# A change to a kernel

A Trainium2 kernel in Tile for eight cores. Each change is traced through the code before it is run; then its result is given, and at the end why.

## The inputs

From the reference program:

~~~python
kernel_name = 'mk_conv_preact_d2_conv_nchw1024_r2_dc38d5'
_drawn_inputs = setup_float32
def setup_float32(seed: int=0):
    np.random.seed(seed)
    _w = jnp.asarray
    def _rec_inputs():
        import jax
        import jax.numpy as jnp
        _gk = jax.random.key(0)
        x = -0.000125 + 0.9999 * jax.random.normal(jax.random.fold_in(_gk, 1), (8, 512, 32, 32), jnp.float32)
        return x
    x = _rec_inputs()
    def _L0_conv_setup():
        import jax, jax.numpy as jnp
        import numpy as np
        CS = 5
        PAD = CS // 2
        EPS = 1e-12
        key = jax.random.key(0)
        k1, k2, k3 = jax.random.split(key, 3)
        B, C, H, W = (8, 512, 32, 32)
        OC, INC = (512, C + CS * CS)
        feature = jax.random.normal(k1, (B, C, H, W), dtype=jnp.float32)
        conv_w = jax.random.normal(k2, (OC, INC), dtype=jnp.float32) * 0.02
        conv_b = jax.random.normal(k3, (OC,), dtype=jnp.float32) * 0.02
        return {'feature': feature, 'conv_w': conv_w, 'conv_b': conv_b}
    _L0_conv_all = _L0_conv_setup()
    _L0_conv_in = {k: v for k, v in _L0_conv_all.items() if k in ('conv_w', 'conv_b')}
    del _L0_conv_all
    def _L1_conv_setup():
        import jax, jax.numpy as jnp
        import numpy as np
        K = 5
        PAD = K // 2
        EPS = 1e-12
        key = jax.random.key(0)
        k1, k2, k3 = jax.random.split(key, 3)
        b, c, h, w = (8, 512, 32, 32)
        out_ch = 512
        feature = jax.random.normal(k1, (b, c, h, w), dtype=jnp.float32)
        conv_w = jax.random.normal(k2, (out_ch, c + K * K), dtype=jnp.float32) * 0.02
        conv_b = jax.random.normal(k3, (out_ch,), dtype=jnp.float32) * 0.02
        return {'feature': feature, 'conv_w': conv_w, 'conv_b': conv_b}
    _L1_conv_all = _L1_conv_setup()
    _L1_conv_in = {k: v for k, v in _L1_conv_all.items() if k in ('conv_w', 'conv_b')}
    del _L1_conv_all
    return {'x': x, 'L0_conv_conv_w': _L0_conv_in['conv_w'], 'L0_conv_conv_b': _L0_conv_in['conv_b'], 'L1_conv_conv_w': _L1_conv_in['conv_w'], 'L1_conv_conv_b': _L1_conv_in['conv_b']}
def setup_float32(seed=0):
    import zlib
    import numpy as np
    out = dict(_drawn_inputs(seed))
    spreads = {}
    factors = {'L0_conv_conv_b': 4.569, 'L1_conv_conv_b': 4.788}
    for name, (base, spread) in spreads.items():
        noise = np.random.default_rng([zlib.crc32(name.encode()), seed]).standard_normal(out[name].shape)
        drawn = base * np.exp(spread * noise) if base else spread * noise
        out[name] = jnp.asarray(drawn.astype(out[name].dtype))
    for name, factor in factors.items():
        out[name] = (out[name] * factor).astype(out[name].dtype)
    return out
def setup_inputs():
    return {k: jnp.asarray(v).astype(jnp.bfloat16) for k, v in setup_float32(0).items()}
~~~

## The kernel

This version passes the check below. Lines that stand in the diff are not repeated here, as marked.

~~~python
import numpy as np
import ml_dtypes
import concourse.bass as bass
from concourse import mybir
from concourse.libnrt import (
    PhysicalAddress,
    get_dma_mask_from_physical,
    logical_to_physical_core_id,
)
F32 = mybir.dt.float32
# ... lines 11 to 20 stand in the diff
N = R * 32
O_BAND, O_C, O_PM = 0, 32, 32 + 1000
N_CONST = 32 + 1125
def make_consts():
    a = np.zeros((128, N_CONST), np.float32)
    q = np.arange(128)
    qr, qc = q // 32, q % 32
    a[:, O_BAND:O_BAND + 32] = np.abs(qc[:, None] - np.arange(32)[None, :]) <= 2
    for pcm in range(5):
        for dr in range(5):
            for qcm in range(5):
                m = pcm * 25 + dr * 5 + qcm
                for s in range(8):
                    a[:, O_C + s * 125 + m] = (qr - (s - 2) == dr - 2) & (qc % 5 == qcm)
                a[:, O_PM + m] = qc % 5 == pcm
    return a.astype(ml_dtypes.bfloat16)
def make_consts32():
    a = np.zeros((128, 144), np.float32)
    q = np.arange(128)
    for g in range(8):
        a[q // 16 == g, g] = 1 / 32.0
        a[q // 16 == g, 8 + g] = 1 / 32.0 / N
        a[g, 16:144] = q // 16 == g
        a[32 + g, 16:144] = q // 16 == g
    return a
def make_edges():
    q = np.arange(128)
    band = (np.abs((q % 32)[:, None] - np.arange(32)[None, :]) <= 2).astype(np.float32)
    a = np.stack([np.concatenate([band, band], 1)] * 2)
# ... lines 50 to 55 stand in the diff
    cst_d = nc.inline_tensor(make_consts(), name="cst_tbl")
    c32_d = nc.inline_tensor(make_consts32(), name="c32_tbl")
    edg_d = nc.inline_tensor(make_edges(), name="edg_tbl")
    id_d = nc.inline_tensor(np.eye(128).astype(ml_dtypes.bfloat16), name="id_tbl")
    with (
        tc.tile_pool(name="const", bufs=1) as cp,
        tc.tile_pool(name="work", bufs=1) as wp,
        tc.psum_pool(name="ps_m", bufs=1) as ps_m,
        tc.psum_pool(name="ps_g", bufs=3) as ps_g,
# ... lines 65 to 144 stand in the diff
        sems = list(cc.sems)
        def arm_info(arm):
            rank = arm.logical % 8
            base = arm.logical - rank
            node = arm.node_id_4
            phys = [logical_to_physical_core_id(base + r, node, trn_type="TRN2") for r in range(8)]
            pas = [PhysicalAddress.from_phys(p, node_id=node) for p in phys]
            def send(dst_rank, dst, src, sem):
                cc.remote_dma(
                    dst, src, remote_sem=sem, pid=pas[dst_rank].pnc, routing_id=pas[dst_rank].rid,
                    dma_engine_mask=get_dma_mask_from_physical(phys[rank], phys[dst_rank]),
                )
# ... lines 157 to 365 stand in the diff
~~~

## The check

Each version is built for the chip and then run in the instruction-level simulator with its race detector on. The run must end, and the outputs must be finite and agree with the reference within bounds. A version can fail by a data race, a semaphore race, a deadlock, NaN or inf, wrong values, a read of memory that it has not written, or a refusal by the build. The simulator fills memory that was never written with NaN and refuses most reads of bytes that still belong to an earlier tile. Tile gives a tile its slot at its first write; tiles of one tag take their slots in the order in which the code first writes them, while other ready work may be reordered; a deadlock over slots is found when the kernel is built.

## Change 1, to the kernel above

~~~diff
--- before.py
+++ after.py
@@ -11,10 +11,11 @@
 BF16 = mybir.dt.bfloat16
 ALU = mybir.AluOpType
 AF = mybir.ActivationFunctionType
-POOL = mybir.EngineType.Pool
-SP = mybir.EngineType.SP
+ENG = mybir.EngineType
+POOL = ENG.Pool
+SP = ENG.SP
 def input_shard_spec():
-    return {"x": (("core_a", "core_b"), None, None, None)}
+    return {"x": (("core_a", "core_b"), None, "hbm", None)}
 R = 16
 S = R + 4
 NB = S // 4
@@ -50,6 +51,71 @@
     a[0, :64, 0:32] = 0
     a[1, 64:, 32:64] = 0
     return a.astype(ml_dtypes.bfloat16)
+class Plan:
+    def __init__(self, bufs):
+        self.bufs = bufs
+        self.tasks = []
+        self.by_name = {}
+    def at(self, name, t):
+        self.by_name[name] = dict(name=name, end=t, eng="")
+    def add(self, name, eng, cost, deps, fn, prio, alloc=None, reads=(), tail=0):
+        t = dict(name=name, eng=eng, cost=cost, deps=list(deps), fn=fn, prio=prio,
+                 alloc=alloc, reads=list(reads), tail=tail, seq=len(self.tasks), end=None)
+        self.tasks.append(t)
+        assert name not in self.by_name, name
+        self.by_name[name] = t
+    def latency(self, a, b):
+        if a == b:
+            return 0 if a == "PE" else 130
+        return 210 if a == "PE" else 160 if a else 0
+    def order(self):
+        readers = {}
+        for t in self.tasks:
+            for k in t["reads"]:
+                readers.setdefault(k, []).append(t)
+        owners = {p: [] for p in self.bufs}
+        free_at = {}
+        todo = list(self.tasks)
+        done = []
+        while todo:
+            cand = {}
+            for t in todo:
+                s = free_at.get(t["eng"], 0)
+                ok = True
+                for d in t["deps"]:
+                    e = self.by_name[d]
+                    if e["end"] is None:
+                        ok = False
+                        break
+                    s = max(s, e["end"] + self.latency(e["eng"], t["eng"]))
+                if ok and t["alloc"]:
+                    pool, _ = t["alloc"]
+                    own = owners[pool]
+                    if len(own) >= self.bufs[pool]:
+                        for r in readers[own[-self.bufs[pool]]]:
+                            if r["end"] is None:
+                                ok = False
+                                break
+                            s = max(s, r["end"] + self.latency(r["eng"], t["eng"]))
+                if ok:
+                    cand.setdefault(t["eng"], []).append((s, t))
+            assert cand, [t["name"] for t in todo]
+            best = None
+            for eng, c in cand.items():
+                s0 = min(s for s, _ in c)
+                s, t = min(((s, t) for s, t in c if s <= s0 + 30), key=lambda x: (x[1]["prio"], x[1]["seq"]))
+                if best is None or s < best[0]:
+                    best = (s, t)
+            s, t = best
+            t["start"] = s
+            free_at[t["eng"]] = s + t["cost"]
+            t["end"] = s + t["cost"] + t["tail"]
+            if t["alloc"]:
+                owners[t["alloc"][0]].append(t["alloc"][1])
+            todo.remove(t)
+            done.append(t)
+        done.sort(key=lambda t: (t["start"], t["seq"]))
+        return done
 def kernel(tc, ins, outs):
     nc = tc.nc
     out = outs[0]
@@ -65,80 +131,53 @@
         tc.psum_pool(name="ps_s", bufs=1) as ps_s,
         tc.psum_pool(name="ps_z", bufs=3) as ps_z,
     ):
-        gath = wp.tile([128, 2, 4, 8, N], BF16, name="gath")
-        x0 = [wp.tile([128, 4, S * 32], BF16, name=f"x0_{i}") for i in range(2)]
-        x1 = [wp.tile([128, S, 4, 32], BF16, name=f"x1_{i}") for i in range(2)]
-        sr = [[wp.tile([40, 8], F32, name=f"sr{l}{i}") for i in range(2)] for l in range(2)]
-        epst = cp.tile([128, 1], F32, name="epst")
-        nc.vector.memset(epst[:], 1e-5)
+        def work(shape, dt, name):
+            return wp.tile(shape, dt, name=name)
+        gath = work([128, 2, 4, 8, N], BF16, "gath")
+        x0 = [work([128, 4, S * 32], BF16, f"x0_{i}") for i in range(2)]
+        x1 = [work([128, S, 4, 32], BF16, f"x1_{i}") for i in range(2)]
+        pk = [work([128, 2, 4, 64], BF16, f"pk_{i}") for i in range(2)]
+        rx = [work([128, 4, 64], BF16, f"rx_{i}") for i in range(2)]
+        sr = [[work([40, 8], F32, f"sr{l}{i}") for i in range(2)] for l in range(2)]
         warm = cp.tile([128, 1], F32, name="warm")
-        nc.scalar.activation(warm[:], epst[:], AF.Sqrt)
+        c32 = cp.tile([128, 144], F32, name="c32")
+        cst = cp.tile([128, N_CONST], BF16, name="cst")
+        edg = cp.tile([128, 64], BF16, name="edg")
+        idt = cp.tile([128, 128], BF16, name="idt")
+        wn = [cp.tile([128, 4, 537], BF16, name=f"wn{l}") for l in range(2)]
+        wt = [cp.tile([128, 4, 512], BF16, name=f"wt{l}") for l in range(2)]
+        we = [cp.tile([128, 4, 5, 5, 5], BF16, name=f"we{l}") for l in range(2)]
+        wv = [cp.tile([126, 512], BF16, name=f"wv{l}") for l in range(2)]
+        ident = idt[:]
+        nc.scalar.dma_start(out=c32[:], in_=c32_d[:, :])
+        for l in range(2):
+            nc.scalar.dma_start(out=wv[l][125:126, :], in_=ins[f"L{l}_conv_conv_b"][None, :])
+        xv = ins["x"].rearrange("b (k p) h w -> b p k (h w)", p=128)
+        def load_x(i):
+            for k in range(4):
+                nc.sync.dma_start(out=x0[i][:, k, 64:64 + N], in_=xv[i, :, k])
+        def load_w(l):
+            src = ins[f"L{l}_conv_conv_w"].rearrange("(t p) i -> p t i", p=128)
+            for t in range(4):
+                nc.sync.dma_start(out=wn[l][:, t], in_=src[:, t])
+        load_x(0)
+        nc.sync.dma_start(out=idt[:], in_=id_d[:, :])
+        load_w(0)
+        load_x(1)
+        nc.sync.dma_start(out=cst[:], in_=cst_d[:, :])
+        par = nc.sync.partition_id() % 2
+        nc.sync.dma_start(out=edg[:], in_=edg_d[bass.ds(par, 1)].rearrange("a p c -> p (a c)"))
+        load_w(1)
+        nc.vector.memset(warm[:], 1.0)
+        nc.scalar.activation(warm[:], warm[:], AF.Square)
         for i in range(2):
             nc.vector.memset(x1[i][:, 0:2], 0.0)
             nc.vector.memset(x1[i][:, S - 2:S], 0.0)
             for l in range(2):
                 nc.vector.memset(sr[l][i][:], 0.0)
-        wn = []
-        def load_w(l):
-            w = cp.tile([128, 4, 537], BF16, name=f"wn{l}")
-            wv_ = ins[f"L{l}_conv_conv_w"].rearrange("(t p) i -> p t i", p=128)
-            for t in range(4):
-                nc.sync.dma_start(out=w[:, t], in_=wv_[:, t])
-            wn.append(w)
-        c32 = cp.tile([128, 144], F32, name="c32")
-        nc.scalar.dma_start(out=c32[:], in_=c32_d[:, :])
-        xv = ins["x"].rearrange("b (k p) h w -> b p k (h w)", p=128)
-        cst = cp.tile([128, N_CONST], BF16, name="cst")
-        edg = cp.tile([128, 64], BF16, name="edg")
-        idt = cp.tile([128, 128], BF16, name="idt")
-        pid = nc.sync.partition_id()
-        par = pid % 2
-        def load_x(i):
-            for k in range(4):
-                nc.sync.dma_start(
-                    out=x0[i][:, k, 64:64 + N], in_=xv[i, :, k, bass.ds(par * 512, 512)]
-                )
-        def load_x_halo(i):
-            nc.sync.dma_start(out=x0[i][:, :, 0:64], in_=xv[i, :, :, bass.ds(par * 448, 64)])
-            nc.sync.dma_start(out=x0[i][:, :, 64 + N:128 + N], in_=xv[i, :, :, 512:576])
-        load_x(0)
-        load_x_halo(0)
-        nc.sync.dma_start(out=idt[:], in_=id_d[:, :])
-        load_w(0)
-        load_x(1)
-        load_x_halo(1)
-        nc.sync.dma_start(out=cst[:], in_=cst_d[:, :])
-        nc.sync.dma_start(out=edg[:], in_=edg_d[bass.ds(par, 1)].rearrange("a p c -> p (a c)"))
-        load_w(1)
-        ident = idt[:]
-        wts, wvs = [], []
-        def prep_weights(l):
-            wt = cp.tile([128, 4, 512], BF16, name=f"wt{l}")
-            for k in range(4):
-                pt = ps_z.tile([128, 512], BF16, name="z", tag="z")
-                for o in range(4):
-                    nc.tensor.transpose(pt[:, o * 128:(o + 1) * 128], wn[l][:, o, k * 128:(k + 1) * 128], ident)
-                (nc.scalar.copy if k % 2 else nc.vector.tensor_copy)(wt[:, k, :], pt[:])
-            we = cp.tile([128, 4, 5, 5, 5], BF16, name=f"we{l}")
-            wsrc = wn[l][:, :, 512:537].rearrange("p t (c d) -> p t d c", d=5)
-            for pcm in range(5):
-                c0 = (2 - pcm) % 5
-                nc.gpsimd.tensor_copy(we[:, :, pcm, :, 0:5 - c0], wsrc[:, :, :, c0:5])
-                if c0:
-                    nc.gpsimd.tensor_copy(we[:, :, pcm, :, 5 - c0:5], wsrc[:, :, :, 0:c0])
-            pv = ps_z.tile([128, 512], BF16, name="z", tag="z")
-            for o in range(4):
-                nc.tensor.transpose(
-                    pv[:125, o * 128:(o + 1) * 128], we[:, o].rearrange("p a b c -> p (a b c)"), ident
-                )
-            wv = cp.tile([126, 512], BF16, name=f"wv{l}")
-            nc.scalar.copy(wv[:125, :], pv[:125, :])
-            nc.scalar.dma_start(out=wv[125:126, :], in_=ins[f"L{l}_conv_conv_b"][None, :])
-            wts.append(wt)
-            wvs.append(wv)
         cc_cm = tc.collective(
             replica_groups=[list(range(8))],
-            shared_outs=[gath[:]] + [t[:] for t in x1] + [t[:] for p in sr for t in p],
+            shared_outs=[gath[:]] + [t[:] for t in x1 + rx] + [t[:] for p in sr for t in p],
             sems=16,
         )
         cc = cc_cm.__enter__()
@@ -157,209 +196,292 @@
             def ninc(src_rank, dst_rank):
                 return bin(get_dma_mask_from_physical(phys[src_rank], phys[dst_rank])).count("1")
             return rank, send, ninc
+        def rows(ap):
+            return ap.rearrange("p (r c) -> p r c", c=32)
         def own(l, i, k):
-            if l == 0:
-                return x0[i][:, k, 64:64 + N].rearrange("p (r c) -> p r c", c=32)
-            return x1[i][:, 2:2 + R, k, :]
+            return rows(x0[i][:, k, 64:64 + N]) if l == 0 else x1[i][:, 2:2 + R, k, :]
         def full(l, i, k):
-            if l == 0:
-                return x0[i][:, k, :].rearrange("p (r c) -> p r c", c=32)
-            return x1[i][:, :, k, :]
-        mvs = {}
-        def mv_tile(l, i):
-            if (l, i) not in mvs:
-                mvs[l, i] = wp.tile([128, 4, 2], F32, name=f"mv{l}{i}")
-            return mvs[l, i]
-        def local_stats(i):
-            st = wp.tile([128, 4, 6], F32, name=f"st{i}")
-            mv = mv_tile(0, i)
+            return rows(x0[i][:, k, :]) if l == 0 else x1[i][:, :, k, :]
+        P = Plan({"m": 1, "g": 3, "s": 1, "z": 3})
+        pools = {"m": ps_m, "g": ps_g, "s": ps_s, "z": ps_z}
+        V, A, G = nc.vector, nc.scalar, nc.gpsimd
+        ps = {}
+        def psum(pool, key, dt=F32):
+            ps[key] = pools[pool].tile([128, 512], dt, name=pool, tag=pool)
+            return ps[key]
+        base = {(0, 0): 0, (0, 1): 100, (1, 0): 200, (1, 1): 300}
+        for i, t0 in ((0, 2300), (1, 5900)):
+            for k in range(4):
+                P.at(f"x{i}{k}", t0 + 400 * k)
+        P.at("c32", 2600)
+        P.at("idt", 4000)
+        P.at("cst", 8600)
+        P.at("edg", 9000)
+        for l, t0 in ((0, 4500), (1, 9400)):
+            for t in range(4):
+                P.at(f"w{l}{t}", t0 + 400 * t)
+        def prep_weights(l, pr):
+            src = wn[l][:, :, 512:537].rearrange("p t (c d) -> p t d c", d=5)
+            all_w = [f"w{l}{t}" for t in range(4)]
+            exp = []
+            for pcm in range(5):
+                c0 = (2 - pcm) % 5
+                for a, b in ((0, 5 - c0), (5 - c0, 5)):
+                    if a < b:
+                        n = f"we{l}{pcm}{a}"
+                        exp.append(n)
+                        P.add(n, "POOL", 175, all_w, lambda pcm=pcm, a=a, b=b, c0=c0: G.tensor_copy(
+                            we[l][:, :, pcm, :, a:b], src[:, :, :, (a + c0) % 5:(a + c0) % 5 + b - a]), pr)
+            for k in range(5):
+                key = f"wz{l}{k}"
+                def tr(k=k, key=key):
+                    t = psum("z", key, BF16)
+                    for o in range(4):
+                        if k < 4:
+                            nc.tensor.transpose(
+                                t[:, o * 128:(o + 1) * 128], wn[l][:, o, k * 128:(k + 1) * 128], ident)
+                        else:
+                            nc.tensor.transpose(
+                                t[:125, o * 128:(o + 1) * 128], we[l][:, o].rearrange("p a b c -> p (a b c)"), ident)
+                def ev(k=k, key=key):
+                    e = V.tensor_copy if l == 0 and k % 2 == 0 else A.copy
+                    if k < 4:
+                        e(wt[l][:, k, :], ps[key][:])
+                    else:
+                        e(wv[l][:125, :], ps[key][:125, :])
+                on_v = l == 0 and k % 2 == 0
+                P.add(f"wtr{l}{k}", "PE", 400 if l == 0 else 280, ["idt"] + (all_w if k < 4 else exp), tr, pr,
+                      alloc=("z", key), reads=[key])
+                P.add(f"wev{l}{k}", "DVE" if on_v else "ACT", 340 if on_v else 480, [f"wtr{l}{k}"], ev, pr, reads=[key])
+        mv = {(l, i): work([128, 4, 2], F32, f"mv{l}{i}") for l in range(2) for i in range(2)}
+        def local_stats(i, pr):
+            st = work([128, 4, 6], F32, f"st{i}")
+            sq = work([128, 3], F32, f"sq{i}")
+            jk = work([128, R, 32], BF16, f"jk{i}")
+            m = mv[0, i]
             for k in range(3):
-                nc.vector.bn_stats(st[:, k, :], own(0, i, k))
-                nc.vector.bn_aggr(mv[:, k, :], st[:, k, :])
-            xk = own(0, i, 3)
-            jk = wp.tile([128, R, 32], BF16, name=f"jk{i}")
-            nc.scalar.activation(jk[:], xk, AF.Identity, scale=1.0 / N, accum_out=mv[:, 3, 0:1])
-            nc.scalar.activation(jk[:], xk, AF.Square, scale=float(N) ** -0.5, accum_out=mv[:, 3, 1:2])
-            sq = wp.tile([128, 3], F32, name=f"sq{i}")
-            nc.vector.tensor_tensor(sq[:], mv[:, 0:3, 0], mv[:, 0:3, 0], ALU.mult)
-            nc.vector.tensor_tensor(mv[:, 0:3, 1], mv[:, 0:3, 1], sq[:], ALU.add)
-        def group_stats(l, i):
-            pg = ps_m.tile([128, 512], F32, name="m", tag="m")
-            g8 = c32[:, 0:8] if l == 0 else c32[:, 8:16]
-            nc.tensor.matmul(
-                pg[:8, 0:8], g8, mv_tile(l, i)[:].rearrange("p a b -> p (a b)"), start=True, stop=True
-            )
-            nc.vector.tensor_copy(sr[l][i][:8], pg[:8, 0:8])
-        def exchange(l, i):
+                P.add(f"bs{i}{k}", "DVE", 602, [f"x{i}{k}"], lambda k=k: V.bn_stats(
+                    st[:, k, :], x0[i][:, k, 64:64 + N]), pr)
+                P.add(f"ba{i}{k}", "DVE", 75, [f"bs{i}{k}"], lambda k=k: V.bn_aggr(m[:, k, :], st[:, k, :]), pr)
+            P.add(f"sq{i}", "DVE", 73, [f"ba{i}{k}" for k in range(3)], lambda: V.tensor_tensor(
+                sq[:], m[:, 0:3, 0], m[:, 0:3, 0], ALU.mult), pr)
+            P.add(f"sa{i}", "ACT", 613, [f"x{i}3"], lambda: A.activation(
+                jk[:], own(0, i, 3), AF.Identity, scale=1.0 / N, accum_out=m[:, 3, 0:1]), pr)
+            P.add(f"sb{i}", "ACT", 613, [f"x{i}3"], lambda: A.activation(
+                jk[:], own(0, i, 3), AF.Square, scale=float(N) ** -0.5, accum_out=m[:, 3, 1:2]), pr)
+            P.add(f"pka{i}", "POOL", 350, [f"x{i}{k}" for k in range(4)], lambda: G.tensor_copy(
+                pk[i][:, 0], x0[i][:, :, 64:128]), pr)
+            P.add(f"pkb{i}", "POOL", 350, [f"x{i}{k}" for k in range(4)], lambda: G.tensor_copy(
+                pk[i][:, 1], x0[i][:, :, N:N + 64]), pr)
+            key = f"sm0{i}"
+            def mm():
+                t = psum("m", key)
+                nc.tensor.matmul(t[:8, 0:8], c32[:, 0:8], m[:].rearrange("p a b -> p (a b)"), start=True, stop=False)
+                nc.tensor.matmul(
+                    t[:8, 0:8].rearrange("p (a b) -> p a b", b=2)[:, 0:3, 1], c32[:, 0:8], sq[:],
+                    start=False, stop=True)
+            P.add(f"sm0{i}", "PE", 150, [f"sq{i}", f"sa{i}", f"sb{i}", "c32"], mm, pr, alloc=("m", key), reads=[key])
+            P.add(f"sc0{i}", "DVE", 73, [f"sm0{i}"], lambda: V.tensor_copy(sr[0][i][:8], ps[key][:8, 0:8]), pr,
+                  reads=[key])
+            exchange(0, i, [f"sc0{i}", f"pka{i}", f"pkb{i}"], pr)
+            hv = x0[i][:].rearrange("p k (e n) -> p k e n", e=5)
+            def hc():
+                for a in (0, S * 32 - 64):
+                    A.copy(x0[i][:, :, a:a + 64], rx[i][:])
+            P.add(f"hc{i}", "ACT", 620, [f"ex0{i}"], hc, pr)
+        def exchange(l, i, deps, pr):
             xt = x1[i]
-            s_s = sems[4 + 2 * l + i]
-            for arm in tc.SwitchCoreId([POOL], n=256):
-                rank, send, _ = arm_info(arm)
-                if l and rank % 2 == 0:
-                    send(rank ^ 1, xt[:, 0:2], xt[:, R:R + 2], sems[i])
-                elif l:
-                    send(rank ^ 1, xt[:, R + 2:R + 4], xt[:, 2:4], sems[i])
-                send(rank ^ 1, sr[l][i][32:40], sr[l][i][:8], s_s)
-            if l:
-                cc.wait_inc(sems[i], 16, acquire=[xt[:, 0:2], xt[:, R + 2:R + 4]])
-            cc.wait_inc(s_s, 16, acquire=[sr[l][i][32:40]])
+            def fn():
+                s_h, s_s = sems[2 * l + i], sems[4 + 2 * l + i]
+                for arm in tc.SwitchCoreId([POOL], n=256):
+                    rank, send, _ = arm_info(arm)
+                    up = rank % 2 == 0
+                    if l == 0:
+                        send(rank ^ 1, rx[i][:], pk[i][:, 1 if up else 0], s_h)
+                    elif up:
+                        send(rank ^ 1, xt[:, 0:2], xt[:, R:R + 2], s_h)
+                    else:
+                        send(rank ^ 1, xt[:, R + 2:R + 4], xt[:, 2:4], s_h)
+                    send(rank ^ 1, sr[l][i][32:40], sr[l][i][:8], s_s)
+                cc.wait_inc(s_h, 16, acquire=[rx[i][:]] if l == 0 else [xt[:, 0:2], xt[:, R + 2:R + 4]])
+                cc.wait_inc(s_s, 16, acquire=[sr[l][i][32:40]])
+            P.add(f"ex{l}{i}", "POOL", 700, deps, fn, pr, tail=900)
         def normalize(l, i):
             u = f"{l}{i}"
-            pg = ps_m.tile([128, 512], F32, name="m", tag="m")
-            nc.tensor.matmul(pg[:, 0:8], c32[:40, 16:144], sr[l][i][:], start=True, stop=True)
-            gs = wp.tile([128, 4, 2], F32, name=f"gs{u}")
-            nc.vector.tensor_copy(gs[:].rearrange("p a b -> p (a b)"), pg[:, 0:8])
-            rs = wp.tile([128, 4], F32, name=f"rs{u}")
-            nc.vector.tensor_tensor(rs[:], gs[:, :, 0], gs[:, :, 0], ALU.mult)
-            nc.vector.tensor_tensor(rs[:], gs[:, :, 1], rs[:], ALU.subtract)
-            nc.vector.tensor_scalar(rs[:], rs[:], 0.0, None, ALU.max)
-            nc.scalar.activation(rs[:], rs[:], AF.Sqrt, bias=epst[:, 0:1])
-            nc.vector.reciprocal(rs[:], rs[:])
-            nb = wp.tile([128, 4], F32, name=f"nb{u}")
-            nc.vector.scalar_tensor_tensor(nb[:], gs[:, :, 0], -1.0, rs[:], ALU.mult, ALU.mult)
-            h = wp.tile([128, 4, S * 32], BF16, name=f"h{u}")
+            pr = base[l, i]
+            rs, msq, nb, var = (work([128, 4], F32, f"{n}{u}") for n in ("rs", "msq", "nb", "var"))
+            h = work([128, 4, S * 32], BF16, f"h{u}")
+            key = f"nm{u}"
+            def mm():
+                nc.tensor.matmul(
+                    psum("m", key)[:, 0:8], c32[:40, 16:144], sr[l][i][:], start=True, stop=True)
+            def gs():
+                return ps[key][:, 0:8].rearrange("p (a b) -> p a b", b=2)
+            P.add(key, "PE", 230, [f"ex{u}", "c32"], mm, pr, alloc=("m", key), reads=[key])
+            P.add(f"msq{u}", "ACT", 190, [key], lambda: A.activation(msq[:], gs()[:, :, 0], AF.Square), pr, reads=[key])
+            P.add(f"var{u}", "DVE", 90, [f"msq{u}"], lambda: V.scalar_tensor_tensor(
+                var[:], gs()[:, :, 1], 1e-5, msq[:], ALU.add, ALU.subtract), pr, reads=[key])
+            P.add(f"pw{u}", "POOL", 200, [f"var{u}"], lambda: G.tensor_scalar(
+                rs[:], var[:], 1e-5, -0.5, ALU.max, ALU.pow), pr)
+            P.add(f"nb{u}", "DVE", 73, [f"pw{u}"], lambda: V.scalar_tensor_tensor(
+                nb[:], gs()[:, :, 0], -1.0, rs[:], ALU.mult, ALU.mult), pr, reads=[key])
+            ready = [f"hc{i}"] if l == 0 else []
             for k in range(4):
-                hv = h[:, k, :].rearrange("p (r c) -> p r c", c=32)
-                if k != 3:
-                    nc.vector.tensor_scalar(
-                        hv, full(l, i, k), rs[:, k:k + 1], nb[:, k:k + 1], ALU.mult, ALU.add
-                    )
+                hv = rows(h[:, k, :])
+                if k != 2:
+                    P.add(f"h{u}{k}", "DVE", 356, [f"nb{u}"] + ready, lambda k=k, hv=hv: V.tensor_scalar(
+                        hv, full(l, i, k), rs[:, k:k + 1], nb[:, k:k + 1], ALU.mult, ALU.add), pr)
                 else:
-                    nc.scalar.activation(hv, full(l, i, k), AF.Identity, bias=nb[:, k:k + 1], scale=rs[:, k:k + 1])
+                    P.add(f"h{u}{k}", "ACT", 813, [f"nb{u}"] + ready, lambda k=k, hv=hv: A.activation(
+                        hv, full(l, i, k), AF.Identity, bias=nb[:, k:k + 1], scale=rs[:, k:k + 1]), pr)
             return h
         def correlate(l, i, h):
             u = f"{l}{i}"
-            n2 = wp.tile([128, NB], F32, name=f"n2{u}")
-            inv = wp.tile([128, NB], F32, name=f"inv{u}")
-            gm = wp.tile([128, NB, 256], BF16, name=f"gm{u}")
-            dg = wp.tile([128, NB, 128], BF16, name=f"dg{u}")
-            junk = wp.tile([128, 128], F32, name=f"junk{u}")
+            pr = base[l, i] + 2
+            n2 = work([128, NB], F32, f"n2{u}")
+            inv = work([128, NB], F32, f"inv{u}")
+            gm = work([128, NB, 256], BF16, f"gm{u}")
+            dg = work([128, NB, 128], BF16, f"dg{u}")
+            junk = work([128, 128], F32, f"junk{u}")
+            im = work([125, N], F32, f"im{u}")
+            sp = work([126, R // 4, 4, 32], BF16, f"sp{u}")
+            nc.gpsimd.memset(sp[:], 1.0)
             for b0 in range(0, NB, 2):
-                nbk = min(2, NB - b0)
-                g = ps_g.tile([128, 2, 256], F32, name="g", tag="g")
-                for j in range(nbk):
-                    b = b0 + j
-                    s0 = 2 if b == 0 else 0
-                    s1 = 6 if b == NB - 1 else 8
+                blocks = range(b0, min(b0 + 2, NB))
+                key = f"g{u}{b0}"
+                for b in blocks:
+                    s0, s1 = (2 if b == 0 else 0), (6 if b == NB - 1 else 8)
                     w0 = (4 * b - 2) * 32
                     for k in range(4):
+                        def mm(b=b, b0=b0, k=k, s0=s0, s1=s1, w0=w0, key=key):
+                            if b == b0 and k == 0:
+                                psum("g", key)
+                            g = ps[key][:].rearrange("p (j c) -> p j c", j=2)
+                            nc.tensor.matmul(
+                                g[:, b - b0, s0 * 32:s1 * 32], h[:, k, b * 128:(b + 1) * 128],
+                                h[:, k, w0 + s0 * 32:w0 + s1 * 32], start=(k == 0), stop=(k == 3))
+                        first = b == b0 and k == 0
+                        prev = [] if first else [f"G{u}{b}{k - 1}"] if k else [f"G{u}{b0}3"]
+                        P.add(f"G{u}{b}{k}", "PE", (s1 - s0) * 18, [f"h{u}{k}"] + prev, mm, pr,
+                              alloc=("g", key) if first else None, reads=[key])
+                def g3(b, b0=b0, key=key):
+                    return ps[key][:].rearrange("p (j c) -> p j c", j=2)[:, b - b0]
+                for b in blocks:
+                    P.add(f"n2{u}{b}", "DVE", 202, [f"G{u}{b}3"], lambda b=b, g3=g3: V.scalar_tensor_tensor(
+                        junk[:], g3(b)[:, 64:192], 1.0, ident, ALU.mult, ALU.mult, accum_out=n2[:, b:b + 1]),
+                        pr - 1, reads=[key])
+                sl = slice(b0, b0 + len(blocks))
+                P.add(f"iv{u}{b0}", "POOL", 200, [f"n2{u}{b}" for b in blocks], lambda sl=sl: G.tensor_scalar(
+                    inv[:, sl], n2[:, sl], 1e-24, -0.5, ALU.max, ALU.pow), pr - 1)
+                for b in blocks:
+                    s0, s1 = (4 if b == 0 else 0), (4 if b == NB - 1 else 8)
+                    bnd = edg[:, 0:32] if b == 0 else edg[:, 32:64] if b == NB - 1 else cst[:, O_BAND:O_BAND + 32]
+                    def gmf(b=b, s0=s0, s1=s1, bnd=bnd, g3=g3):
+                        V.scalar_tensor_tensor(
+                            rows(gm[:, b, s0 * 32:s1 * 32]), rows(g3(b)[:, s0 * 32:s1 * 32]), inv[:, b:b + 1],
+                            bnd[:, None, :].to_broadcast([128, s1 - s0, 32]), ALU.mult, ALU.mult)
+                    P.add(f"gm{u}{b}", "DVE", 396 if s1 - s0 == 8 else 263, [f"iv{u}{b0}", "cst", "edg"], gmf, pr - 1,
+                          reads=[key])
+                    P.add(f"dg{u}{b}", "ACT", 293, [f"iv{u}{b0}"], lambda b=b: A.activation(
+                        dg[:, b, :], ident, AF.Copy, scale=inv[:, b:b + 1]), pr - 1)
+            def imm():
+                nc.tensor.matmul(
+                    psum("g", f"im{u}")[:125, :N], cst[:, O_PM:O_PM + 125],
+                    dg[:].rearrange("p a b -> p (a b)")[:, 64:64 + N], start=True, stop=True)
+            P.add(f"imm{u}", "PE", 280, [f"dg{u}{b}" for b in range(NB)], imm, pr - 1,
+                  alloc=("g", f"im{u}"), reads=[f"im{u}"])
+            P.add(f"imc{u}", "ACT", 478, [f"imm{u}"], lambda: A.copy(im[:], ps[f"im{u}"][:125, :N]), pr - 1,
+                  reads=[f"im{u}"])
+            def smm():
+                gmv = gm[:].rearrange("p b (s c) -> p b s c", c=32)
+                t = psum("s", f"s{u}")[:].rearrange("p (j b c) -> p j b c", j=4, c=32)
+                for j in range(4):
+                    for n, (s, b0) in enumerate(((j, 1), (j + 4, 0))):
+                        c0 = O_C + s * 125
                         nc.tensor.matmul(
-                            g[:, j, s0 * 32:s1 * 32], h[:, k, b * 128:(b + 1) * 128],
-                            h[:, k, w0 + s0 * 32:w0 + s1 * 32],
-                            start=(k == 0), stop=(k == 3),
-                        )
-                for j in range(nbk):
-                    b = b0 + j
-                    nc.vector.scalar_tensor_tensor(
-                        junk[:], g[:, j, 64:192], 1.0, ident, ALU.mult, ALU.mult,
-                        accum_out=n2[:, b:b + 1],
-                    )
-                sl = slice(b0, b0 + nbk)
-                nc.scalar.activation(inv[:, sl], n2[:, sl], AF.Sqrt)
-                nc.vector.tensor_scalar(inv[:, sl], inv[:, sl], 1e-12, None, ALU.max)
-                nc.vector.reciprocal(inv[:, sl], inv[:, sl])
-                for j in range(nbk):
-                    b = b0 + j
-                    s0 = 4 if b == 0 else 0
-                    s1 = 4 if b == NB - 1 else 8
-                    bnd = edg[:, 0:32] if b == 0 else edg[:, 32:64] if b == NB - 1 else cst[:, O_BAND:O_BAND + 32]
-                    nc.vector.scalar_tensor_tensor(
-                        gm[:, b, s0 * 32:s1 * 32].rearrange("p (s c) -> p s c", c=32),
-                        g[:, j, s0 * 32:s1 * 32].rearrange("p (s c) -> p s c", c=32),
-                        inv[:, b:b + 1],
-                        bnd[:, None, :].to_broadcast([128, s1 - s0, 32]),
-                        ALU.mult, ALU.mult,
-                    )
-                    nc.scalar.activation(dg[:, b, :], ident, AF.Copy, scale=inv[:, b:b + 1])
-            return gm, dg
-        def vol(l, i, gm, dg):
+                            t[:125, j], cst[:, c0:c0 + 125], gmv[:, b0:b0 + R // 4, s, :],
+                            start=(n == 0), stop=(n == 1))
+            P.add(f"smm{u}", "PE", 600, [f"gm{u}{b}" for b in range(NB)] + ["cst"], smm, pr - 1,
+                  alloc=("s", f"s{u}"), reads=[f"s{u}"])
+            P.add(f"sp{u}", "DVE", 602, [f"smm{u}", f"imc{u}"], lambda: V.tensor_tensor(
+                sp[:125], ps[f"s{u}"][:125].rearrange("p (j b c) -> p b j c", j=4, c=32),
+                im[:].rearrange("p (b j c) -> p b j c", j=4, c=32), ALU.mult), pr - 1, reads=[f"s{u}"])
+            return sp
+        def conv(l, i, h, sp):
             u = f"{l}{i}"
-            im = wp.tile([125, N], F32, name=f"im{u}")
-            pi = ps_g.tile([128, 512], F32, name="gi", tag="g")
-            nc.tensor.matmul(
-                pi[:125, :N], cst[:, O_PM:O_PM + 125],
-                dg[:].rearrange("p a b -> p (a b)")[:, 64:64 + N], start=True, stop=True,
-            )
-            nc.scalar.copy(im[:], pi[:125, :N])
-            sp = wp.tile([126, R // 4, 4, 32], BF16, name=f"sp{u}")
-            nc.gpsimd.memset(sp[:], 1.0)
-            ps = ps_s.tile([128, 4, R // 4, 32], F32, name="s", tag="s")
-            gmv = gm[:].rearrange("p b (s c) -> p b s c", c=32)
-            for j in range(4):
-                for t, (s, b0) in enumerate(((j, 1), (j + 4, 0))):
-                    c0 = O_C + s * 125
+            pr = base[l, i] + 3
+            jk = work([128, R, 32], BF16, f"jc{u}")
+            m1 = mv[1, i]
+            for o in range(4):
+                key = f"z{u}{o}"
+                dst = x1[i][:, 2:2 + R, o, :] if l == 0 else rows(gath[:, i, o, 0])
+                for k in range(4):
+                    def mm(o=o, k=k, key=key):
+                        if k == 0:
+                            psum("z", key)
+                        nc.tensor.matmul(
+                            ps[key][:], wt[l][:, k, o * 128:(o + 1) * 128], h[:, k, 64:64 + N],
+                            start=(k == 0), stop=False)
+                    P.add(f"zm{u}{o}{k}", "PE", 280, [f"h{u}{k}", f"wev{l}{k}"] + ([f"zm{u}{o}{k - 1}"] if k else []),
+                          mm, pr + 1, alloc=("z", key) if k == 0 else None, reads=[key])
+                def vm(o=o, key=key):
                     nc.tensor.matmul(
-                        ps[:125, j, :, :], cst[:, c0:c0 + 125], gmv[:, b0:b0 + R // 4, s, :],
-                        start=(t == 0), stop=(t == 1),
-                    )
-            nc.vector.tensor_tensor(
-                sp[:125], ps[:125].rearrange("p j b c -> p b j c"),
-                im[:].rearrange("p (b j c) -> p b j c", j=4, c=32), ALU.mult,
-            )
-            return sp
-        def conv(l, i, h, sp, dst):
-            jk = wp.tile([128, R, 32], BF16, name=f"jc{l}{i}")
-            for o in range(4):
-                z = ps_z.tile([128, N], F32, name="z", tag="z")
-                for k in range(4):
+                        ps[key][:], wv[l][:, o * 128:(o + 1) * 128], sp[:].rearrange("p a b c -> p (a b c)"),
+                        start=False, stop=True)
+                P.add(f"zv{u}{o}", "PE", 280, [f"zm{u}{o}3", f"sp{u}", f"wev{l}4"], vm, pr, reads=[key])
+                if l == 0:
+                    P.add(f"ev{u}{o}", "DVE", 602, [f"zv{u}{o}"], lambda o=o, key=key, dst=dst: V.scalar_tensor_tensor(
+                        dst, rows(ps[key][:]), 0.0, own(0, i, o), ALU.max, ALU.add, accum_out=m1[:, o, 0:1]),
+                        pr - 1, reads=[key])
+                    P.add(f"es{u}{o}", "ACT", 613, [f"ev{u}{o}"], lambda o=o, dst=dst: A.activation(
+                        jk[:], dst, AF.Square, accum_out=m1[:, o, 1:2]), pr - 1)
+                elif o % 2 == 0:
+                    P.add(f"ev{u}{o}", "DVE", 602, [f"zv{u}{o}"], lambda o=o, key=key, dst=dst: V.scalar_tensor_tensor(
+                        dst, rows(ps[key][:]), 0.0, own(1, i, o), ALU.max, ALU.add), pr - 1, reads=[key])
+                else:
+                    rl = work([128, N], BF16, f"rl{u}{o}")
+                    P.add(f"er{u}{o}", "ACT", 480, [f"zv{u}{o}"], lambda rl=rl, key=key: A.activation(
+                        rl[:], ps[key][:], AF.Relu), pr - 1, reads=[key])
+                    P.add(f"ev{u}{o}", "DVE", 340, [f"er{u}{o}"], lambda o=o, rl=rl, dst=dst: V.tensor_tensor(
+                        dst, rows(rl[:]), own(1, i, o), ALU.add), pr - 1)
+                if l and o % 2:
+                    P.add(f"ga{i}{o}", "POOL", 500, [f"ev{u}{o - 1}", f"ev{u}{o}"],
+                          lambda o=o: gather(i, (o - 1, o)), pr - 1)
+            if l == 0:
+                key = f"sm1{i}"
+                def mm():
                     nc.tensor.matmul(
-                        z[:], wts[l][:, k, o * 128:(o + 1) * 128], h[:, k, 64:64 + N],
-                        start=(k == 0), stop=False,
-                    )
-                nc.tensor.matmul(
-                    z[:], wvs[l][:, o * 128:(o + 1) * 128],
-                    sp[:].rearrange("p a b c -> p (a b c)"), start=False, stop=True,
-                )
-                kw = {} if l else dict(accum_out=mv_tile(1, i)[:, o, 0:1])
-                nc.vector.scalar_tensor_tensor(
-                    dst(o), z[:].rearrange("p (r c) -> p r c", c=32), 0.0, own(l, i, o),
-                    ALU.max, ALU.add, **kw,
-                )
-                if l == 0:
-                    nc.scalar.activation(jk[:], dst(o), AF.Square, accum_out=mv_tile(1, i)[:, o, 1:2])
-            if l == 0:
-                group_stats(1, i)
-        def back(l, i, h, dst):
-            gm, dg = correlate(l, i, h)
-            sp = vol(l, i, gm, dg)
-            conv(l, i, h, sp, dst)
-        def x1_dst(i):
-            return lambda o: x1[i][:, 2:2 + R, o, :]
-        def y_dst(i):
-            return lambda o: gath[:, i, o, 0].rearrange("p (r c) -> p r c", c=32)
+                        psum("m", key)[:8, 0:8], c32[:, 8:16], m1[:].rearrange("p a b -> p (a b)"),
+                        start=True, stop=True)
+                P.add(key, "PE", 150, [f"es{u}{o}" for o in range(4)], mm, pr - 2, alloc=("m", key), reads=[key])
+                P.add(f"sc1{i}", "DVE", 73, [key], lambda: V.tensor_copy(sr[1][i][:8], ps[key][:8, 0:8]), pr - 2,
+                      reads=[key])
+                exchange(1, i, [f"sc1{i}"] + [f"ev{u}{o}" for o in range(4)], pr - 2)
         ov = out.rearrange("(q i) (t p) (f r) w -> i t p q f (r w)", i=2, p=128, f=2)
-        def gather():
+        def gather(i, os):
             for arm in tc.SwitchCoreId([POOL, SP], n=256):
                 rank, send, ninc = arm_info(arm)
-                for i in range(2):
-                    for o in range(4):
-                        sem = sems[8 + 4 * i + o]
-                        if rank == 0:
-                            cc.wait_inc(sem, sum(ninc(r, 0) for r in range(1, 8)), acquire=[gath[:, i, o, 1:8]])
-                            for q0 in (0, 2):
-                                nc.sync.dma_start(
-                                    out=ov[i, o, :, q0:q0 + 2],
-                                    in_=gath[:, i, o, 2 * q0:2 * q0 + 4, :].rearrange("p (q f) n -> p q f n", f=2),
-                                )
-                        else:
-                            send(0, gath[:, i, o, rank], gath[:, i, o, 0], sem)
-        local_stats(0)
-        group_stats(0, 0)
-        prep_weights(0)
-        exchange(0, 0)
-        ha = normalize(0, 0)
-        local_stats(1)
-        group_stats(0, 1)
-        exchange(0, 1)
-        hb = normalize(0, 1)
-        back(0, 0, ha, x1_dst(0))
-        exchange(1, 0)
-        ha = normalize(1, 0)
-        back(0, 1, hb, x1_dst(1))
-        prep_weights(1)
-        exchange(1, 1)
-        hb = normalize(1, 1)
-        back(1, 0, ha, y_dst(0))
-        back(1, 1, hb, y_dst(1))
-        gather()
+                for o in os:
+                    sem = sems[8 + 4 * i + o]
+                    if rank == 0:
+                        cc.wait_inc(sem, sum(ninc(r, 0) for r in range(1, 8)), acquire=[gath[:, i, o, 1:8]])
+                        for q0 in (0, 2):
+                            nc.sync.dma_start(
+                                out=ov[i, o, :, q0:q0 + 2],
+                                in_=gath[:, i, o, 2 * q0:2 * q0 + 4, :].rearrange("p (q f) n -> p q f n", f=2))
+                    else:
+                        send(0, gath[:, i, o, rank], gath[:, i, o, 0], sem)
+        local_stats(0, -20)
+        prep_weights(0, -10)
+        local_stats(1, 1)
+        for l in range(2):
+            for i in range(2):
+                h = normalize(l, i)
+                sp = correlate(l, i, h)
+                conv(l, i, h, sp)
+        prep_weights(1, 150)
+        plan = P.order()
+        with tc.manual_schedule(engines={ENG.PE, ENG.Activation, ENG.DVE, ENG.Pool}):
+            for t in plan:
+                t["fn"]()
         cc_cm.__exit__(None, None, None)
~~~

### Trace

1. Hunks in order.
 - Engine aliases go through `ENG`. `input_shard_spec` now also splits the third axis of `x`.
 - Class `Plan` is new: a list scheduler that runs in Python.
 - Tiles gain `pk` and `rx`. `epst` goes. `rx` joins `shared_outs`. `load_x` reads the whole shard and `load_x_halo` is gone.
 - Stats, exchange, normalize, correlate and conv become closures given to `P.add`. Pools m/g/s/z stay at 1, 3, 1 and 3 banks.
 - Halo semaphores become `sems[2 * l + i]`. `gather` is called per pair of output tiles. The planned tasks are emitted under `tc.manual_schedule`.

2. Shapes of the input. With the rows split in two, a core has 16 rows, so `xv[i, :, k]` has 512 elements and fills `x0[i][:, k, 64:64 + N]` exactly. The meaning of "hbm" as an axis is not printed. The former code took rows by `par`, and ranks `r` and `r ^ 1` were the two halves of one image; that pairing matches the new axis.

3. Does the halo carry the right rows? Even ranks hold rows 0-15 and must send rows 14 and 15. Plane 1 of `pk` is `x0[i][:, :, N:N + 64]`, columns 512 to 576, the last two own rows. Odd ranks send plane 0, columns 64 to 128, their first two rows. `hc` writes `rx` at 0 and at 576, so one end is right and the other is a finite copy at the image border. Does that false end reach the result? `edg` zeroes partitions 0-63 of block 0 for parity 0 and partitions 64-127 of the last block for parity 1, and `gm` is multiplied by it. The centres, `64:64 + N`, are own rows only. The false rows are masked.

4. Who writes `rx` before its read? Only the peer's send; `cc.wait_inc(s_h, 16, acquire=[rx[i][:]])` precedes `hc`, which depends on `ex0{i}`. It has no local write, as `gath[..., 1:8]` has none, and each `rx` is used once. Semaphores: halo takes 0-3, statistics 4-7, gather 8-15. Each has one waiter and one use, so no wait is shared.

5. Layer 0 statistics. For k 0-2, `m` holds mean and variance; the matmul of `sq` adds mean squared to columns 1, 3, 5 of `t[:8, 0:8]`. The first matmul has `start=True` over all 8 columns, so the bits there are set and the second accumulates, as the Trainium skill states under PSUM. Column 7 already holds E[x²] from `sb`. `sc0` runs after both, and PE completes matmuls in order. The second one's `stop=True` covers only three columns; the same page says the last flag has no effect.

6. Normalization. `var` = E[x²] + 1e-5 - mean², then `max` 1e-5 and `pow` -0.5 on Pool: equal to the former clamp at 0 followed by the 1e-5 bias. `var` and `nb` each have one PSUM input plus one SBUF input. Pool's operands `var`, `rs`, `n2`, `inv` are all SBUF. The Trainium skill does not say whether Pool takes `pow`; nothing printed refuses it. `inv` = max(n2, 1e-24)^-0.5 equals 1/max(norm, 1e-12).

7. Since emission order now defines the dependences, could a read be emitted before its write? `done` is sorted by start, and every dependency ends before its user starts, costs being positive. Readers checked:
 - `h` needs `nb` (through it `pw`), plus `hc` in layer 0; in layer 1 `ex1{i}` comes through `nm`.
 - `smm` needs all `gm`; `imm` all `dg`; `zv` needs `sp`, `wev{l}4` and `zm..3`; row 125 of `sp` comes from a memset and row 125 of `wv` from a DMA, both emitted before the plan.
 - `sm1` waits for four `es`, each behind its `ev`. `ex1` waits for every `ev` and `sc1`.
 - `pka`, `bs`, `wtr` read DMA-loaded tiles, emitted before the plan.
 Each has its writer ahead.

8. Late-binding closures. Loop variables are defaulted (`k=k`, `key=key`, `hv=hv`, `g3=g3`). In `conv`, `key` is rebound to `sm1{i}` after the loop; loop closures took theirs as defaults, and the two later ones want the last value. `i` in the gather lambda is `conv`'s parameter. No stale binding.

9. Slots. For pool z, allocation n requires all readers of n-3 to have ended before it starts; by induction older ones are done too. All allocators are on PE, so allocation order equals sorted order. Reader lists, among others: z has `zm`, `zv`, `ev` or `er`; g has `G`, `n2`, `gm`; m under `nm` has `msq`, `var`, `nb`; all users are listed. Emission thus never opens a fourth z tile with an unfinished reader still to come.

10. Can the planner itself stick? Three z groups could wait for `zv`, which needs `wev{l}4`, which needs a z slot. First trip: `sa0`, `sb0` run about 3500-4726, `ex00` starts near 5480 and ends near 7080; the nine `we0` copies finish on Pool near 7750, so `wtr04` starts near 7900. `h000` needs `pw00` near 8400, so `zm0000` comes after. For layer 1, `wtr14` has priority 150 against 204 for `zm10`, and its weights are there at 10600, long before `ex10`. Layer 0's z groups need nothing from layer 1 weights. No cycle appears on this count.

11. Bank sharing in g. Block b+1 is multiplied into the same bank that `n2{u}{b}` reads, and the plan lets them overlap. Tile serializes two engines on one bank within a tensor, in emission order, which is acyclic. The second block's `start=True` clears bits only after the first group has closed; `prev` names `G{u}{b0}3`. Data stay for `gm`. The reads are ordered.

12. Unwritten parts of `gm`: block 0 skips slots 0-3, block 4 skips 4-7. `smm` reads blocks 1-4 for j 0-3 and blocks 0-3 for j+4. Neither gap is read. `im` has 125 partitions and `sp[:125]` matches; the axes "p (j b c) -> p b j c" agree with `t[:125, j]`.

13. Gather on rank 0 blocks Pool until all seven ranks have sent. Every rank has the same plan, so any exchange that a peer needs before its own `ga` is also before rank 0's `ga`. No cross-core cycle. The SP arm's stores read `gath` after `acquire`, with slot 0 written by `ev`.

14. Space: `gath` 65536 bytes, x0 and x1 20480, four `h` 20480, weights about 21000, the rest well under 60000; far from 208 KiB. Writing `relu` to bf16 before the add costs only rounding.

15. Weighing: no fault was followed to a failure. The riskiest new access is the read of `rx` by `hc`, closed by the `wait_inc` with `acquire=[rx[i][:]]`. Residual doubt lies in `pow` on Pool, in `SwitchCoreId` within `manual_schedule`, and in the planner's unsimulated later trips. The forecast is a pass.

Verdict before the run: it passes the check (chance of passing: 77 in 100).

### Result

The version was refused by the build.

~~~text
AssertionError: tensor_scalar on nc.gpsimd: op0=max and op1=pow must each be one of bypass, add, subtract, mult, max, min, is_equal, is_gt, is_ge, is_le, is_lt, the Pool engine's TENSOR_SCALAR op set (neuron-cc: NCC_IXCG966 "Instruction engine check failed (Pool)"; a bit-vector op pair is a Vector-engine-only form there, NCC_IBIR766). not_equal and the bit-vector ops run on nc.vector.tensor_scalar; divide, pow, mod and abs_max on neither engine's tensor_scalar
~~~

## Trying a fix

The message refuses a `tensor_scalar` on `nc.gpsimd` with op0=max and op1=pow: `pow` is outside the Pool set and available on neither engine's `tensor_scalar`. Two added tasks issue that pair: `pw{u}`, which makes `rs` from `var` with 1e-5 and -0.5, and `iv{u}{b0}`, which makes `inv` from `n2` with 1e-24 and -0.5. Both replaced the former square root and reciprocal. Moving them to `nc.vector` would not help. A repair can supply the same inverse roots this way: for `rs` a clamp at 1e-5, `AF.Sqrt` on ScalarE, then `reciprocal` on VectorE; for `inv` the root, a clamp at 1e-12, then the reciprocal. Each step gets its own planned task, with the final names `pw` and `iv` kept for the dependents. `var` already includes epsilon, so `epst` is not needed.

~~~diff
--- before.py
+++ after.py
@@ -322,6 +322,8 @@
             P.add(f"var{u}", "DVE", 90, [f"msq{u}"], lambda: V.scalar_tensor_tensor(
                 var[:], gs()[:, :, 1], 1e-5, msq[:], ALU.add, ALU.subtract), pr, reads=[key])
-            P.add(f"pw{u}", "POOL", 200, [f"var{u}"], lambda: G.tensor_scalar(
-                rs[:], var[:], 1e-5, -0.5, ALU.max, ALU.pow), pr)
+            P.add(f"pm{u}", "DVE", 73, [f"var{u}"], lambda: V.tensor_scalar(
+                var[:], var[:], 1e-5, None, ALU.max), pr)
+            P.add(f"pq{u}", "ACT", 190, [f"pm{u}"], lambda: A.activation(rs[:], var[:], AF.Sqrt), pr)
+            P.add(f"pw{u}", "DVE", 73, [f"pq{u}"], lambda: V.reciprocal(rs[:], rs[:]), pr)
             P.add(f"nb{u}", "DVE", 73, [f"pw{u}"], lambda: V.scalar_tensor_tensor(
                 nb[:], gs()[:, :, 0], -1.0, rs[:], ALU.mult, ALU.mult), pr, reads=[key])
@@ -372,6 +374,10 @@
                         pr - 1, reads=[key])
                 sl = slice(b0, b0 + len(blocks))
-                P.add(f"iv{u}{b0}", "POOL", 200, [f"n2{u}{b}" for b in blocks], lambda sl=sl: G.tensor_scalar(
-                    inv[:, sl], n2[:, sl], 1e-24, -0.5, ALU.max, ALU.pow), pr - 1)
+                P.add(f"iq{u}{b0}", "ACT", 190, [f"n2{u}{b}" for b in blocks], lambda sl=sl: A.activation(
+                    inv[:, sl], n2[:, sl], AF.Sqrt), pr - 1)
+                P.add(f"ix{u}{b0}", "DVE", 73, [f"iq{u}{b0}"], lambda sl=sl: V.tensor_scalar(
+                    inv[:, sl], inv[:, sl], 1e-12, None, ALU.max), pr - 1)
+                P.add(f"iv{u}{b0}", "DVE", 73, [f"ix{u}{b0}"], lambda sl=sl: V.reciprocal(
+                    inv[:, sl], inv[:, sl]), pr - 1)
                 for b in blocks:
                     s0, s1 = (4 if b == 0 else 0), (4 if b == NB - 1 else 8)
~~~

No `pow` remains, and the replacements use forms that the passing kernel used. Task names stay unique, each step depends on its predecessor, and no tile is added. The inserted tasks need no PSUM slot, so a held m or g bank adds no cycle. The planned order shifts, and the build stopped before later emissions, so a hidden fault in the scheduled gather or in a later planner trip remains possible. A pass is more likely than not. Chance of passing: 69 in 100.

The patched version passed the check.

The run confirms that no refused pair is left and that the values hold; the patched version was not run on a chip. The patch cures the fault for the check. It gives up a part of the change: both inverse roots leave Pool for ScalarE and VectorE, as before. By the message's list, a clamp with `ALU.max` alone could have stayed on Pool. No run tested the two hunks apart.

## Why change 1 failed

The rule comes from the build's message: both ops of a Pool `tensor_scalar` must be in its listed set. Before the change nothing asked for a power there: `AF.Sqrt` on `nc.scalar`, `nc.vector.reciprocal` and a VectorE clamp made both values. Which call was met first is not named; likely a `pw` task, since every `iv` depends on products of an `h` that depends on `pw`.

On a chip. The build refuses this version, so no program exists and nothing reaches a chip.

The trace in hindsight. Step 6 went wrong. It picked out the right operation but added "nothing printed refuses it", so absence of a rule served as permission. The printed diff gave a warning: the removed lines made the same values with `AF.Sqrt` on `nc.scalar`, then `nc.vector.reciprocal`, so `ALU.pow` on `G` was a new op on a new engine in two places, with no precedent in the passing code. That shows an open risk, though the op set itself appears only in the message. Step 15 did list `pow` among the doubts, yet the forecast stayed at a pass.

The first sentence of step 13 is also false: `cc.wait_inc` by default only declares a count and holds no engine, so rank 0's Pool is not blocked by `gather`; accesses of the acquired buffers wait. Its conclusion of no cycle does not need that claim.

Step 7 counts every `wtr` among the readers of DMA-loaded tiles. `wtr{l}4` reads `we`, which the Pool copies write; it depends on all nine of them through `exp`, so its writers are ahead and the step's conclusion stands.

Step 14's "far from 208 KiB" is too strong: the remainder, which it did not add up, comes to about 47000 bytes, and the whole to about 175000 of about 212800 bytes per partition, so it fits with less room than the step says.

Step 10's "near 8400" for `pw00` leaves out the ACT tasks that the planner puts ahead of `msq00`, `sa1` and `hc0` among them; by the printed costs it ends past 9000, which only helps the step's conclusion.

The other doubts of step 15, `SwitchCoreId` within `manual_schedule` and the planner's later trips, did not come true in the patched version, which passed with both in place.

To carry over. When a change moves arithmetic to `nc.gpsimd`, check each ALU op against what that engine's instruction form accepts: by the message `pow` is in neither engine's `tensor_scalar`, while the patched version makes the inverse root with `AF.Sqrt` on `nc.scalar` and `nc.vector.reciprocal`.
